# A change to a kernel

A Trainium2 kernel in raw Bass. Each change is traced through the code before it is run; then its result is given, and at the end why.

## The inputs

From the reference program:

~~~python
kernel_name = 'mk_adaln_d2_jaxref_r8_8c3f34'
~~~

The reference program's inputs, by name, type and shape:

~~~text
L0_attn_x: float32 [1, 2048, 128]
L0_attn_Wq: float32 [128, 128]
L0_attn_bq: float32 [128]
L0_attn_Wk: float32 [128, 128]
L0_attn_bk: float32 [128]
L0_attn_Wv: float32 [128, 128]
L0_attn_bv: float32 [128]
L0_ffn_cn_w1: float32 [128, 128]
L0_ffn_cn_b1: float32 [128]
L0_ffn_cn_w2: float32 [128, 64]
L0_ffn_cn_b2: float32 [64]
L0_ffn_cn_w3: float32 [64, 32]
L0_ffn_cn_b3: float32 [32]
L0_ffn_cn_w4: float32 [32, 1]
L0_ffn_cn_b4: float32 [1]
L0_ffn_gc_w1: float32 [128, 64]
L0_ffn_gc_b1: float32 [64]
L0_ffn_gc_w2: float32 [64, 32]
L0_ffn_gc_b2: float32 [32]
L0_ffn_gc_w3: float32 [32, 1]
L0_ffn_gc_b3: float32 [1]
L0_ffn_adaptive_range: float32 [1]
L0_c: float32 [1, 128]
L0_wmod: float32 [128, 768]
L1_attn_W_qkv: float32 [128, 384]
L1_attn_b_qkv: float32 [384]
L1_attn_W_proj: float32 [128, 128]
L1_attn_b_proj: float32 [128]
L1_ffn_w_router: float32 [8, 128]
L1_ffn_w_fc: float32 [8, 64, 128]
L1_ffn_w_proj: float32 [8, 128, 64]
L1_c: float32 [1, 128]
L1_wmod: float32 [128, 768]
~~~

## The kernel

This version passes the check below. Parts that the changes do not touch are left out, as marked.

~~~python
from contextlib import ExitStack
import concourse.bass as bass
from concourse import mybir
P = 128
C = 512
TPC = C // P
ALU = mybir.AluOpType
ACT = mybir.ActivationFunctionType
AX = mybir.AxisListType
F32 = mybir.dt.float32
BF16 = mybir.dt.bfloat16
LN_EPS = 1e-5
# ... lines 13 to 21 left out
def build(nc, x, Wq, bq, Wk, bk, Wv, bv, cn_w1, cn_b1, cn_w2, cn_b2, cn_w3, cn_b3, cn_w4, cn_b4,
          gc_w1, gc_b1, gc_w2, gc_b2, gc_w3, gc_b3, adaptive_range, c0, wmod0,
          W_qkv, b_qkv, W_proj, b_proj, w_router, w_fc, w_proj, c1, wmod1, out):
    _, S, D = x.shape
    T = S // P
    G = S // C
    H2, H3 = cn_w2.shape[1], cn_w3.shape[1]
    assert D == P and H2 == 64 and H3 == 32 and T == 16
    SCALE0 = float(D) ** -0.5
    SCALE1 = float(HEAD_DIM_L1) ** -0.5
    with ExitStack() as ctx:
        def sb(name, shape, dt=F32):
            return ctx.enter_context(nc.sbuf_tensor(name, shape, dt))
        def sem(name):
            return ctx.enter_context(nc.semaphore(name))
# ... lines 37 to 39 left out
        qT = sb("qT", [P, S])
        kT = sb("kT", [P, S])
# ... lines 42 to 48 stand in the diff
        epsilon = sb("epsilon", [P, TPC])
        expert_sel = sb("expert_sel", [EXPERTS, TPC, 2, 64], BF16)
        tie_rank = sb("tie_rank", [P, T, EXPERTS])
# ... lines 52 to 57 stand in the diff
        tanh_c = sb("tanh_c", [P, 2])
# ... lines 59 to 64 stand in the diff
        gate_mag = sb("gate_mag", [P, 3, P])
        gate_row = sb("gate_row", [P, 3, P])
        gcol_sign = sb("gcol_sign", [P, 1])
        gcol_mag = sb("gcol_mag", [P, 1])
        gb0_col = sb("gb0_col", [P, 1])
# ... lines 70 to 116 left out
        mv = sb("mv", [P, 4 * T, 2])
        veps = sb("veps", [P, 4 * T])
# ... lines 119 to 127 stand in the diff
        rinv = sb("rinv", [P, T])
        scores = sb("scores", [P, 2, S])
# ... lines 130 to 132 left out
        mult = sb("mult", [P, S], BF16)
# ... lines 134 to 141 left out
        q1T = qT
        a1 = scores[:, 0, :].rearrange("p (r u t) -> p r u t", r=2, u=2)
        th = scores[:, 1, :].rearrange("p (r u t) -> p r u t", r=2, u=2)
# ... lines 145 to 147 left out
        a2 = sb("a2", [P, 2, C])
        a3 = sb("a3", [2 * H3, 2, C])
        warm = sb("warm", [P, 1])
        lg = sb("lg", [P, T, EXPERTS])
        lgmax = sb("lgmax", [P, T])
        ranked = sb("ranked", [P, T, EXPERTS])
# ... lines 154 to 162 stand in the diff
        b5 = ctx.enter_context(nc.psum_tensor("b5", [P, C], F32))
        b6 = ctx.enter_context(nc.psum_tensor("b6", [P, C], F32))
        b7 = ctx.enter_context(nc.psum_tensor("b7", [P, C], F32))
        bank = [sc4[:, i, :] for i in range(4)] + [b[:, :] for b in (b4, b5, b6, b7)]
# ... lines 167 to 185 stand in the diff
        wmoe_ready = sem("wmoe_ready")
        wvp_psum = sem("wvp_psum")
# ... lines 188 to 195 left out
        side_psum = sem("side_psum")
        side_ready = sem("side_ready")
        lnT_psum = sem("lnT_psum")
        lnT_ready = sem("lnT_ready")
# ... lines 200 to 202 left out
        score_psum = sem("score_psum")
        negmax_ready = sem("negmax_ready")
# ... lines 205 to 207 left out
        attn_psum = sem("attn_psum")
# ... lines 209 to 233 left out
        p1T_ready = sem("p1T_ready")
        attn1_psum = sem("attn1_psum")
# ... lines 236 to 248 left out
        def nchunks(i):
            return (i + TPC) // TPC
        def first_chunk(i):
            return sum(nchunks(j) for j in range(i))
        def width(i, c):
            return min(C, (i + 1) * P - c * C)
        SRING = 4
        REST = ((0, 3), (0, 4), (0, 5), (1, 0), (1, 1), (1, 3), (1, 4))
        KV_RING = (2, 3, 0, 1)
# ... lines 258 to 264 stand in the diff
        ONEHOT_PARTS = ((0, 8), (8, 12), (12, 16))
        def onehot_psum(h):
            a, b = ONEHOT_PARTS[h]
            at = (0, 0, 4 * P)[h]
            return oh_ps[min(h, 1)][0:EXPERTS, at:at + (b - a) * P]
# ... lines 270 to 275 stand in the diff
        out_t = out.rearrange("a (t p) d -> p (a t) d", p=P)
        def col(w):
            return w.rearrange("(p a) -> p a", a=1)
        block = ctx.enter_context(nc.Block())
# ... lines 280 to 292 stand in the diff
            for n in range(3):
                sp.dma_start(bqkv1[:, n:n + 1], col(b_qkv[n * P:(n + 1) * P])).then_inc(ld_l1, 16)
            sp.dma_start(wr_raw[:, :], w_router).then_inc(ld_moe, 16)
            for c in range(TPC):
                sp.dma_start(wfc_raw[:, c, :],
                             w_fc[2 * c:2 * c + 2, :, :].rearrange("u h d -> (u h) d")).then_inc(ld_moe, 16)
            sp.dma_start(wpr_raw[:, :, :], w_proj.rearrange("e d h -> d e h")).then_inc(ld_moe, 16)
            for dst, src in ((w1s[:, :], cn_w1), (w2s[:, :], cn_w2), (g1s[:, :], gc_w1), (g2s[:, :], gc_w2),
                             (g3s[:, :], gc_w3), (w4s[0:H3, :], cn_w4), (w4s[H3:2 * H3, :], cn_w4),
                             (cb1[:, :], col(cn_b1)), (cb2[0:H2, :], col(cn_b2)), (cb2[H2:P, :], col(cn_b2)),
                             (cb3[0:H3, :], col(cn_b3)), (cb3[H3:2 * H3, :], col(cn_b3)),
                             (cb4[:, :], cn_b4.partition_broadcast(P)), (gb1s[:, :], col(gc_b1)),
                             (gb2s[:, :], col(gc_b2)), (gb3s[:, :], gc_b3.partition_broadcast(P)),
                             (arange[:, :], adaptive_range.partition_broadcast(P))):
                sp.dma_start(dst, src).then_inc(ld_ffn0, 16)
            sp.wait_ge(consts_ready, 1)
            for u in range(2):
                sp.dma_start(w3s[u * H2:(u + 1) * H2, u * H3:(u + 1) * H3], cn_w3).then_inc(ld_ffn0, 16)
            for g in range(G):
                sp.wait_ge(out_ready, g + 1)
                sp.dma_start(out_t[:, g * TPC:(g + 1) * TPC, :],
                             xres[:, g * TPC:(g + 1) * TPC, :]).then_inc(stored, 16)
            sp.wait_ge(stored, 16 * G)
        FFN_LOADS = 19
# ... lines 317 to 323 stand in the diff
            pool.memset(epsilon[:, :], LN_EPS)
# ... lines 325 to 351 stand in the diff
                                   pattern=[[-1, 32]], channel_multiplier=1)
            pool.affine_select(out=expert_sel[:, :, :, :], in_=expert_sel[:, :, :, :],
                               compare_op=ALU.not_equal, fill=1.0, base=0,
                               pattern=[[-2, TPC], [-1, 2], [0, 64]],
                               channel_multiplier=1).then_inc(consts_ready, 1)
            pool.wait_ge(bias_row_ready, 1)
            for g in range(G):
                pool.wait_ge(norm_ready, g + 1)
                pool.tensor_tensor(xres[:, g * TPC:(g + 1) * TPC, :], xres[:, g * TPC:(g + 1) * TPC, :],
                                   add0_row[:, :].unsqueeze(1).to_broadcast([P, TPC, P]),
                                   ALU.add).then_inc(res_biased, 1)
# ... lines 363 to 367 left out
            for g in range(G):
                pool.wait_ge(norm_ready, 2 * G + g + 1)
                pool.tensor_tensor(xres[:, g * TPC:(g + 1) * TPC, :], xres[:, g * TPC:(g + 1) * TPC, :],
                                   add1_row[:, :].unsqueeze(1).to_broadcast([P, TPC, P]),
                                   ALU.add).then_inc(res_biased, 1)
# ... lines 373 to 376 left out
                place_query(j, u)
            def last_rstd(g):
# ... lines 379 to 385 stand in the diff
            place_query(0, 0)
            place_query(1, 1)
# ... lines 388 to 398 left out
            last_rstd(G - 1)
        @block.scalar
# ... lines 401 to 410 stand in the diff
            nc.scalar.activation(wqkvT0[:, 0:2, :], bank[0].rearrange("p (n e) -> p n e", n=4)[:, 0:2, :],
                                 ACT.Copy).then_inc(w0T_ready, 1)
            def affine(dst, g, src, layer, shift, scale):
                return nc.scalar.activation(dst[:, g * C:(g + 1) * C], src, ACT.Identity,
                                            bias=modc[:, layer, shift:shift + 1],
                                            scale=modp[:, layer, scale:scale + 1])
            def fetch_side(j):
                act.wait_ge(side_psum, j + 1)
                g, what, src = j // 4, j % 4, side_bank(j)
                if j >= QKV_JOBS:
                    ins = affine(yT, j - QKV_JOBS, src, 0, 3, 4)
                elif what == 0:
                    ins = affine(hT, g, src, 0, 0, 1)
# ... lines 424 to 453 stand in the diff
            def gelu1(r, cyc):
                for u in range(2):
                    act.wait_ge(h1_psum[r], cyc * 2 + (u + 1))
                    nc.scalar.activation(a1[:, r, u, :], bank[2 * r + u], ACT.Gelu, bias=cb1[:, :])\
                  .then_inc(h1_ready[r], 1)
            def gelu2(r, cyc):
                act.wait_ge(h2_psum[r], cyc + 1)
                nc.scalar.activation(a2[:, r, :], bank[4 + r], ACT.Gelu, bias=cb2[:, :]).then_inc(h2_ready[r], 1)
            def gelu3(r, cyc):
                act.wait_ge(h3_psum[r], cyc + 1)
                nc.scalar.activation(a3[:, r, :], bank[4 + r][0:2 * H3, :], ACT.Gelu, bias=cb3[:, :])\
# ... lines 465 to 476 left out
            nc.scalar.activation(g_a1[:, :], bank[5][0:H2, 0:1], ACT.Gelu, bias=gb1s[:, :]).then_inc(gc_ready, 1)
            act.wait_ge(gc_psum, 2)
            nc.scalar.activation(g_a2[:, :], bank[5][0:H3, 0:1], ACT.Gelu, bias=gb2s[:, :]).then_inc(gc_ready, 1)
# ... lines 480 to 497 left out
            def fetch_feature_major(dst, g, src, n):
                nc.scalar.activation(dst[:, g * C:(g + 1) * C], src, ACT.Identity,
                                     bias=bqkv1[:, n:n + 1]).then_inc(kv_ready, 1)
            job = 0
            for g in range(G):
                act.wait_ge(lnT_psum, g + 1)
                affine(hT, g, bank[6 + g % 2], 1, 0, 1).then_inc(lnT_ready, 1)
                for what in range(3 if g == 0 else 2):
                    src = bank[KV_RING[job % 4]]
# ... lines 507 to 510 left out
                    elif what == 1:
                        nc.scalar.activation(v[:, g * TPC:(g + 1) * TPC, :],
                                             src.rearrange("p (t e) -> p t e", t=TPC), ACT.Copy).then_inc(kv_ready, 1)
# ... lines 514 to 518 left out
            def fetch_scores(j, u, c):
                act.wait_ge(s1_psum, j * G + (c + 1))
                nc.scalar.activation(scores[:, u, c * C:(c + 1) * C], bank[c], ACT.Copy).then_inc(s1_ready, 1)
            def sign_scores(j, u):
                act.wait_ge(s1_ready, j * G + G)
                nc.scalar.activation(sign[:, u, 0, :], scores[:, u, :], ACT.Sign, bias=edge_bias[:, 0:1],
                                     scale=SCALE1)
                nc.scalar.activation(sign[:, u, 1, :], scores[:, u, :], ACT.Sign, bias=edge_bias[:, 1:2],
                                     scale=SCALE1).then_inc(signs_ready, 1)
            def attend_act(j, u, scores_too):
                act.wait_ge(bands_done, j + 1)
# ... lines 530 to 541 stand in the diff
                    fetch_scores(j, j, c)
                    if j == 1 and c < G - 1:
# ... lines 544 to 548 left out
            def last_affine(g):
                act.wait_ge(lnT_psum, G + g + 1)
                affine(hT, g, LAST_LN_BANK[g], 1, 3, 4).then_inc(lnT_ready, 1)
# ... lines 552 to 561 left out
            def fetch_onehot(h):
                a, b = ONEHOT_PARTS[h]
                act.wait_ge(ohT_psum, h + 1)
                nc.scalar.activation(ohT[:, a * P:b * P], onehot_psum(h), ACT.Copy).then_inc(ohT_ready, 1)
            for n in range(G * TPC):
                act.wait_ge(fc_psum, n + 1)
                nc.scalar.activation(relu_h[:, n % 2, :], bank[FC_BANK[n % 2]], ACT.Relu).then_inc(relu_ready, 1)
# ... lines 569 to 579 left out
        def _(dve):
            links = [0]
            def link(ins):
                links[0] += 1
                ins.then_inc(dve_chain, 1)
                dve.wait_ge(dve_chain, links[0])
            def nrm_free(n):
                if n < G:
                    dve.wait_ge(side_psum, 4 * n + 1)
                elif n < 2 * G:
                    dve.wait_ge(side_psum, QKV_JOBS + n - G + 1)
                else:
                    dve.wait_ge(lnT_psum, n - 2 * G + 1)
            def ln_stats(n, g):
                for t in range(TPC):
                    last = nc.vector.bn_stats(st[:, n * TPC + t, :], xres[:, g * TPC + t, :])
                link(last)
# ... lines 597 to 599 left out
            def ln_norm(n, g):
                dve.wait_ge(rstd_ready, n + 1)
                if n >= G:
                    nrm_free(n - G)
                for t in range(TPC):
                    k = n * TPC + t
                    last = nc.vector.tensor_scalar(nrm[:, n % G, t, :], xres[:, g * TPC + t, :],
                                                   mv[:, k, 0:1], rstd[:, k:k + 1], ALU.subtract, ALU.mult)
# ... lines 608 to 613 stand in the diff
                                                in1=c_col[:, :], op0=ALU.add, op1=ALU.mult))
            for n in range(2):
# ... lines 616 to 624 stand in the diff
                                                    op0=ALU.add, op1=ALU.mult))
                link(nc.vector.tensor_scalar(mag, mag, GATE_FLOOR, None, ALU.max))
                last = nc.vector.scalar_tensor_tensor(out=out, in0=sgn, scalar=-1.0, in1=mag,
                                                      op0=ALU.add, op1=ALU.mult)
                if done is None:
                    link(last)
                else:
# ... lines 632 to 659 stand in the diff
                nc.vector.tensor_scalar(g3b[:, :], ones[0:H3, :], g3s[:, :], None, ALU.mult)
                nc.vector.tensor_scalar(cb4h[:, :], cb4[:, :], 0.5, None, ALU.mult)
                nc.vector.tensor_scalar(gb3h[:, :], gb3s[:, :], 0.5, None, ALU.mult)
                nc.vector.tensor_scalar(cpl_b[:, :], arange[:, :], 0.3, None, ALU.mult)
                dve.wait_ge(ld_l1, 96)
                nc.vector.tensor_scalar(bv1_b[:, :], ones[:, :], bqkv1[:, 2:3], None, ALU.mult)\
                  .then_inc(ffn_w_ready, 1)
            def later_weights():
# ... lines 668 to 671 left out
                nc.vector.tensor_tensor(wpr[:, :, :], bank[1].rearrange("p (c e) -> p c e", c=TPC),
                                        gate_row[:, 2, :].unsqueeze(1).to_broadcast([P, TPC, P]), ALU.mult)\
                  .then_inc(wmoe_ready, 1)
            def row_max(i):
# ... lines 676 to 691 stand in the diff
                dve.wait_ge(pT_psum, q + 1)
                nc.vector.tensor_copy(pT[:, q % 2, 0:n, :],
                                      bank[5 + q % 2][:, 0:n * P].rearrange("p (t q) -> p t q", t=n))\
                  .then_inc(pT_ready, 1)
            def context_part(k):
                dve.wait_ge(side_ready, QKV_JOBS + k + 1)
# ... lines 698 to 712 stand in the diff
                    later_weights()
                    for k in range(G - 1):
                        context_part(k)
# ... lines 716 to 723 stand in the diff
                                               in1=xres[:, i, :], op0=ALU.mult, op1=ALU.add).then_inc(attn_added, 1)
                if i % TPC == TPC - 1:
                    dve.wait_ge(attn_added, i + 1)
                    ln_stats(G + i // TPC, i // TPC)
            ln_norm(2 * G - 1, G - 1)
# ... lines 729 to 731 left out
            link(nc.vector.reduce_sum(ctx_sum[:, :], ctx_parts[:, :], AX.X))
            nc.vector.tensor_scalar(ctx_mean[:, :], ctx_sum[:, :], 1.0 / S, None, ALU.mult).then_inc(ctx_ready, 1)
            dve.wait_ge(wvp_psum, 1)
            nc.vector.tensor_tensor(wvp1[:, :], bank[4][:, 0:P], gate_row[:, 1, :], ALU.mult)
# ... lines 736 to 742 left out
            base = links[0]
            dve.wait_ge(tw_ready, G)
            def coupling(r, u, cyc):
                dve.wait_ge(th_ready[r], cyc * 2 + (u + 1))
                nc.vector.tensor_scalar(cpl[:, r, u, :], th[:, r, u, :], cpl_b[:, :], cpl_a[:, :],
                                        ALU.mult, ALU.add).then_inc(dve_chain, 1)
            def couple(r, cyc, at):
                for u in range(2):
# ... lines 751 to 755 left out
                    nc.vector.tensor_tensor(loss[:, r, u, :], cpl[:, r, u, :], ys, ALU.mult).then_inc(dve_chain, 1)
                    dve.wait_ge(dve_chain, at + (2 * u + 2))
                    nc.vector.tensor_tensor(ys, ys, gain[:, r, u, :], ALU.add).then_inc(y_ready[r], 1)
# ... lines 759 to 785 left out
            def bands(j, u, at, i=None, t=None):
# ... lines 787 to 802 left out
                nc.vector.tensor_scalar(band_sum[:, 1, :], band[:, 2, :], BAND_STEPS[2], BAND_BASE,
                                        ALU.mult, ALU.add).then_inc(dve_chain, 1)
# ... lines 805 to 823 left out
            def add_attention(i, u, t):
                dve.wait_ge(attn1_psum, i + 1)
                nc.vector.scalar_tensor_tensor(out=attended[:, t, :], in0=bank[6][:, 0:P], scalar=rinv1[:, u:u + 1],
                                               in1=xres[:, bass.ds(i, 1), :].rearrange("p a d -> p (a d)"),
                                               op0=ALU.mult, op1=ALU.add).then_inc(attn1_added, 1)
# ... lines 829 to 838 left out
            base = links[0]
# ... lines 840 to 891 left out
            for g in range(G):
                for c in range(TPC):
# ... lines 894 to 898 left out
                    nc.vector.tensor_tensor(picked[:, n % 2, :], lrelu2[:, n % 2, :], bank[PICK_BANK[n % 2]], ALU.mult)\
# ... lines 900 to 906 left out
        def _(pe):
            mm = nc.tensor.matmul
            tr = nc.tensor.transpose
            def mod_column(dst, n, j):
# ... lines 911 to 926 stand in the diff
                    last = tr(dst[:, t * P:(t + 1) * P], nrm[:, n % G, t, :], ident[:, :])
                return last
            def side_job(j):
                if j > 4:
                    pe.wait_ge(side_ready, j)
                g, what, dst = j // 4, j % 4, side_bank(j)
                if j >= QKV_JOBS:
                    last = ln_transpose(G + j - QKV_JOBS, dst)
                elif what == 0:
                    last = ln_transpose(g, dst)
                elif what == 3:
                    for t in range(TPC):
                        last = mm(dst[:, t * P:(t + 1) * P], hT[:, g * C + t * P:g * C + (t + 1) * P],
                                  wqkvT0[:, 2, :], start=True, stop=True)
                else:
# ... lines 942 to 953 stand in the diff
                mod_row(bank[7][:, 2 * P:3 * P], 1, 5).then_inc(mod_psum, 1)
            def score_chunks(i):
                for c in range(nchunks(i)):
                    q = first_chunk(i) + c
# ... lines 958 to 965 stand in the diff
                if q >= 2:
# ... lines 967 to 979 stand in the diff
                    k = c * TPC + b
                    last = mm(bank[7][:, 0:P], pT[:, q % 2, b, :], v[:, k, :], start=(k == 0), stop=(k == i))
                if c == nchunks(i) - 1:
                    last.then_inc(attn_psum, 1)
            def later_weights():
                pe.wait_ge(ld_l1, 96)
                pe.wait_ge(ld_moe, 96)
                for c in range(TPC):
                    tr(bank[0][:, c * P:(c + 1) * P], wfc_raw[:, c, :], ident[:, :])
                    tr(bank[1][:, c * P:(c + 1) * P],
                       wpr_raw[:, 2 * c:2 * c + 2, :].rearrange("p u h -> p (u h)"), ident[:, :])
# ... lines 991 to 1005 stand in the diff
                    weigh_values(i, c)
# ... lines 1007 to 1010 left out
            def layer1(r, cyc):
                for u in range(2):
                    k = chunk_of(r, u)
                    pe.wait_ge(y_ready[r], cyc * 2 + (u + 1))
                    mm(bank[2 * r + u], w1s[:, :], yT[:, k * C:(k + 1) * C], start=True, stop=True).then_inc(h1_psum[r], 1)
            def twisted(k):
                mm(bank[TWIST_BANK[k]], twist[:, :], yT[:, k * C:(k + 1) * C], start=True, stop=True)\
# ... lines 1018 to 1024 left out
            pe.wait_ge(side_ready, QKV_JOBS + G)
# ... lines 1026 to 1028 left out
            mm(bank[4][:, P:2 * P], bv1_b[:, :], wproj1[:, :], start=True, stop=True).then_inc(wvp_psum, 1)
            pe.wait_ge(ctx_ready, 1)
            mm(bank[5][0:H2, 0:1], g1s[:, :], ctx_mean[:, :], start=True, stop=True).then_inc(gc_psum, 1)
# ... lines 1032 to 1036 left out
            def layer3(r, cyc):
                pe.wait_ge(h2_ready[r], cyc + 1)
                mm(bank[4 + r][0:2 * H3, :], w3s[:, :], a2[:, r, :], start=True, stop=True).then_inc(h3_psum[r], 1)
# ... lines 1040 to 1045 left out
            mm(bank[5][0:H3, 0:1], g2s[:, :], g_a1[:, :], start=True, stop=True).then_inc(gc_psum, 1)
            pe.wait_ge(gc_ready, 2)
            mm(bank[5][:, 0:1], g3b[:, :], g_a2[:, :], start=True, stop=True).then_inc(gc_psum, 1)
# ... lines 1049 to 1061 left out
            def output(g):
                r, u = 1 - g // 2, g % 2
                pe.wait_ge(gain_ready, g + 1)
                for t in range(TPC):
                    dst = bank[FFN_OUT_BANK[g]][:, t * P:(t + 1) * P]
# ... lines 1067 to 1080 left out
            for g in range(G):
# ... lines 1082 to 1084 left out
                if g >= 2:
                    pe.wait_ge(lnT_ready, g - 1)
# ... lines 1087 to 1089 left out
                pe.wait_ge(lnT_ready, g + 1)
                for what in range(3 if g == 0 else 2):
                    dst = bank[KV_RING[job % 4]]
# ... lines 1093 to 1095 left out
                    if what == 1:
                        for t in range(TPC):
                            last = mm(dst[:, t * P:(t + 1) * P], hT[:, g * C + t * P:g * C + (t + 1) * P],
                                      wvp1[:, :], start=True, stop=True)
                    else:
                        last = features(dst, g, 1 if what == 0 else 0)
                    last.then_inc(kv_psum, 1)
            def score_tile(j, u, first=False):
                pe.wait_ge(q1_ready, j + 1)
                for c in range(G):
                    if not first:
                        pe.wait_ge(s1_ready, (j - 1) * G + (c + 1))
                    mm(bank[c], qbuf[:, u, :], kT[:, c * C:(c + 1) * C], start=True, stop=True).then_inc(s1_psum, 1)
# ... lines 1109 to 1133 stand in the diff
                features(bank[(4, 5, 7)[g - 1]], g, 0).then_inc(kv_psum, 1)
            score_tile(1, 1)
            for u in range(2):
                score_tile(2 + u, u)
                attend(u, u, first=(u == 0))
            with pe.Fori(1, T // 2 - 2) as pair:
                for u in range(2):
                    score_tile(pair * 2 + (2 + u), u)
                    attend(pair * 2 + u, u)
# ... lines 1143 to 1153 stand in the diff
                    k = g * TPC + t
                    last = mm(bank[LOGIT_BANK][:, k * EXPERTS:(k + 1) * EXPERTS], hT[:, k * P:(k + 1) * P], wrT[:, :],
                              start=True, stop=True)
                return last
            def expand(n):
                g, c = n // TPC, n % TPC
                mm(bank[FC_BANK[n % 2]], wfcT[:, c, :], hT[:, g * C:(g + 1) * C], start=True, stop=True).then_inc(fc_psum, 1)
            def pick(n):
                g, c = n // TPC, n % TPC
                mm(bank[PICK_BANK[n % 2]], expert_sel[:, c, :, :].rearrange("p u h -> p (u h)"),
                   ohT[:, g * C:(g + 1) * C], start=True, stop=True).then_inc(mask_psum, 1)
# ... lines 1165 to 1180 left out
            ln_transpose(4 * G - 2, LAST_LN_BANK[2]).then_inc(lnT_psum, 1)
# ... lines 1182 to 1191 left out
            pe.wait_ge(p1T_ready, G * T)
            for n in range(G * TPC):
# ... lines 1194 to 1201 left out
                if n == 2:
                    ln_transpose(4 * G - 1, LAST_LN_BANK[3]).then_inc(lnT_psum, 1)
# ... lines 1204 to 1229 left out
~~~

## The check

Each version is built for the chip and then run in the instruction-level simulator with its race detector on. The run must end, and the outputs must be finite and agree with the reference within bounds. A version can fail by a data race, a semaphore race, a deadlock, NaN or inf, wrong values, a read of memory that it has not written, or a refusal by the build. The simulator fills memory that was never written with NaN and refuses most reads of bytes that still belong to an earlier tile. The race detector takes semaphore waits and drains, with what follows from them, as order. Queue order serves between TensorE's matmuls and transposes, except in the row-tile case below; on another engine it does not order a compute instruction's write after an earlier compute instruction's read, whatever the distance. It also counts as data races, when nothing orders them, two engines on one PSUM bank and 32-partition quadrant, reads included; two matmuls from different row tiles of one tiling mode into one bank and quadrant; and two Pool instructions in which different Q7 cores both read or both write the same 16 partitions, the cores being counted from each operand's start partition. A wait on an engine's compute instruction covers its earlier compute instructions. Most reads of SBUF or PSUM bytes last written under another tensor's name are refused, padding included.

## Change 1, to the kernel above

~~~diff
--- before.py
+++ after.py
@@ -42,7 +42,7 @@
         v = sb("v", [P, T, D])
         ident = sb("ident", [P, P])
         identb = sb("identb", [P, P], BF16)
-        causal = sb("causal", [P, P])
+        causal = sb("causal", [P, P], BF16)
         twist = sb("twist", [P, P])
         ones = sb("ones", [P, P])
         neghalf = sb("neghalf", [P, TPC])
@@ -52,6 +52,7 @@
         wqkv0_raw = sb("wqkv0_raw", [P, 3, P])
         wqkvT0 = sb("wqkvT0", [P, 3, P])
         bqk0 = sb("bqk0", [P, 2])
+        bq0_scaled = sb("bq0_scaled", [P, 1])
         wvT0_raw = sb("wvT0_raw", [P, P])
         bv_row = sb("bv_row", [P, P])
         c_col = sb("c_col", [P, 2])
@@ -59,6 +60,7 @@
         silu_col = sb("silu_col", [P, 2])
         silu_b = sb("silu_b", [P, 2, P])
         wmod = sb("wmod", [P, 2, 6 * P])
+        mod_raw = sb("mod_raw", [P, 3, P])
         modc = sb("modc", [P, 2, 6])
         modp = sb("modp", [P, 2, 6])
         gate_sign = sb("gate_sign", [P, 3, P])
@@ -119,9 +121,8 @@
         rstd = sb("rstd", [P, 4 * T])
         nrm = sb("nrm", [P, G, TPC, P])
         probs = sb("probs", [P, 2, S])
-        pT = sb("pT", [P, 2, TPC, P])
+        pT = sb("pT", [P, 4, TPC, P])
         mx = sb("mx", [P, T, G])
-        mrow = sb("mrow", [P, T])
         negmax = sb("negmax", [P, T])
         rs = sb("rs", [P, T, G])
         rsum = sb("rsum", [P, T])
@@ -154,9 +155,10 @@
         best = sb("best", [P, T])
         onehot = sb("onehot", [P, T, EXPERTS], BF16)
         ohT = sb("ohT", [EXPERTS, S], BF16)
-        relu_h = sb("relu_h", [P, 2, C])
-        lrelu2 = sb("lrelu2", [P, 2, C])
-        picked = sb("picked", [P, 2, C])
+        relu_h = scores[:, 0, 0:2 * C].rearrange("p (r t) -> p r t", r=2)
+        lrelu2 = scores[:, 0, 2 * C:4 * C].rearrange("p (r t) -> p r t", r=2)
+        picked = scores[:, 1, 0:2 * C].rearrange("p (r t) -> p r t", r=2)
+        probs0 = [probs[:, 0, :], probs[:, 1, :], scores[:, 0, :]]
         act2 = probs[:, :, :].rearrange("p b (c t) -> p b c t", c=TPC)
         sc4 = ctx.enter_context(nc.psum_tensor("sc4", [P, 4, C], F32))
         b4 = ctx.enter_context(nc.psum_tensor("b4", [P, C], F32))
@@ -167,19 +169,22 @@
         oh_ps = [bank[0].bitcast(BF16), b6[:, :].bitcast(BF16)]
         ld_x = [sem(f"ld_x{g}") for g in range(G)]
         ld_attn0 = sem("ld_attn0")
+        ld_bias0 = sem("ld_bias0")
         ld_c = sem("ld_c")
-        ld_wmod = [sem(f"ld_wmod{n}") for n in range(2)]
+        ld_wmod = [sem(f"ld_wmod{n}") for n in range(3)]
         ld_ffn0 = sem("ld_ffn0")
         ld_l1 = sem("ld_l1")
         ld_moe = sem("ld_moe")
         pool_chain = sem("pool_chain")
         ident_ready = sem("ident_ready")
+        causal_ready = sem("causal_ready")
         consts_ready = sem("consts_ready")
         tanh_c_ready = sem("tanh_c_ready")
         silu_ready = sem("silu_ready")
         w0T_psum = sem("w0T_psum")
         w0T_ready = sem("w0T_ready")
         mod_psum = sem("mod_psum")
+        mod_fetched = sem("mod_fetched")
         mod_ready = sem("mod_ready")
         w1T_psum = sem("w1T_psum")
         wv1T_ready = sem("wv1T_ready")
@@ -258,7 +263,8 @@
         KV_JOBS = 2 * G + 1
         TWIST_BANK = (6, 0, 1, 7)
         FFN_OUT_BANK = (0, 1, 4, 5)
-        LAST_LN_BANK = [bank[b] for b in (7, 7, 0, 7)]
+        TURN_BANK = (4, 5, 7, 4)
+        LAST_LN_BANK = [bank[b] for b in (5, 7, 0, 7)]
         LOGIT_BANK = 1
         FC_BANK = (2, 3)
         PICK_BANK = (5, 0)
@@ -270,6 +276,11 @@
         QKV_JOBS = 4 * G
         def chunk_of(r, u):
             return 2 * (1 - r) + u
+        def tiles_ahead(i):
+            if i + 2 < 2 * TPC:
+                return [i + 2]
+            return [i + 1] if 2 * TPC <= i + 1 < T else []
+        SIDE_STEPS = QKV_JOBS + G - 1 - 5
         def side_bank(j):
             return bank[4 + j] if j < 4 else bank[4]
         x_t = x.rearrange("a (t p) d -> p (a t) d", p=P)
@@ -280,13 +291,15 @@
         @block.sync
         def _(sp):
             sp.dma_start(xres[:, 0:TPC, :], x_t[:, 0:TPC, :]).then_inc(ld_x[0], 16)
-            sp.dma_start(wmod[:, 0, :], wmod0).then_inc(ld_wmod[0], 16)
+            sp.dma_start(wmod[:, 0, 0:3 * P], wmod0[:, 0:3 * P]).then_inc(ld_wmod[0], 16)
             for n, w in enumerate((Wq, Wk, Wv)):
                 sp.dma_start(wqkv0_raw[:, n, :], w).then_inc(ld_attn0, 16)
-            sp.dma_start(wmod[:, 1, :], wmod1).then_inc(ld_wmod[1], 16)
             for g in range(1, G):
                 sp.dma_start(xres[:, g * TPC:(g + 1) * TPC, :],
                              x_t[:, g * TPC:(g + 1) * TPC, :]).then_inc(ld_x[g], 16)
+                if g == 1:
+                    sp.dma_start(wmod[:, 0, 3 * P:6 * P], wmod0[:, 3 * P:6 * P]).then_inc(ld_wmod[1], 16)
+                    sp.dma_start(wmod[:, 1, :], wmod1).then_inc(ld_wmod[2], 16)
             sp.dma_start(wqkv1[:, :, :], W_qkv.rearrange("d (n e) -> d n e", n=3)).then_inc(ld_l1, 16)
             sp.dma_start(wproj1[:, :], W_proj).then_inc(ld_l1, 16)
             sp.dma_start(bproj_row[:, :], b_proj.partition_broadcast(P)).then_inc(ld_l1, 16)
@@ -317,7 +330,6 @@
         @block.gpsimd
         def _(pool):
             pool.memset(ident[:, :], 0.0)
-            pool.memset(causal[:, :], 0.0)
             pool.memset(ones[:, :], 1.0)
             pool.memset(edge_bias[:, 0:1], -BAND_EDGES[2])
             pool.memset(edge_bias[:, 1:2], -BAND_EDGES[3])
@@ -325,27 +337,29 @@
             pool.memset(neghalf[:, :], -0.5).then_inc(pool_chain, 1)
             pool.wait_ge(pool_chain, 1)
             pool.affine_select(out=ident[:, :], in_=ident[:, :], compare_op=ALU.not_equal, fill=1.0,
+                               base=0, pattern=[[-1, P]], channel_multiplier=1).then_inc(ident_ready, 1)
+            pool.memset(causal[:, :], 0.0)
+            pool.memset(identb[:, :], 0.0).then_inc(pool_chain, 1)
+            pool.wait_ge(pool_chain, 2)
+            pool.affine_select(out=identb[:, :], in_=identb[:, :], compare_op=ALU.not_equal, fill=1.0,
                                base=0, pattern=[[-1, P]], channel_multiplier=1)
             pool.affine_select(out=causal[:, :], in_=causal[:, :], compare_op=ALU.is_ge, fill=MASKED,
-                               base=0, pattern=[[-1, P]], channel_multiplier=1).then_inc(ident_ready, 1)
+                               base=0, pattern=[[-1, P]], channel_multiplier=1).then_inc(causal_ready, 1)
             def ln_rstd(ph, g):
                 n = ph * G + g
                 s = slice(n * TPC, (n + 1) * TPC)
                 pool.wait_ge(stats_ready, n + 1)
                 pool.tensor_scalar(veps[:, s], mv[:, s, 1], LN_EPS, None, ALU.add).then_inc(pool_chain, 1)
-                pool.wait_ge(pool_chain, n + (2 if ph == 0 else 3))
+                pool.wait_ge(pool_chain, n + (3 if ph == 0 else 4))
                 pool.tensor_tensor(rstd[:, s], veps[:, s], neghalf[:, :], ALU.pow).then_inc(rstd_ready, 1)
             for g in range(G):
                 ln_rstd(0, g)
             pool.memset(w3s[:, :], 0.0)
-            pool.memset(identb[:, :], 0.0)
             pool.memset(twist[:, :], 0.0)
             for e in range(EXPERTS):
                 pool.memset(tie_rank[:, :, e:e + 1], float(EXPERTS - e))
             pool.memset(expert_sel[:, :, :, :], 0.0).then_inc(pool_chain, 1)
-            pool.wait_ge(pool_chain, 2 + G)
-            pool.affine_select(out=identb[:, :], in_=identb[:, :], compare_op=ALU.not_equal, fill=1.0,
-                               base=0, pattern=[[-1, P]], channel_multiplier=1)
+            pool.wait_ge(pool_chain, 3 + G)
             for j0, src, sgn in ((0, 64, 1.0), (32, 96, -1.0), (64, 0, -1.0), (96, 32, 1.0)):
                 pool.affine_select(out=twist[:, j0:j0 + 32], in_=twist[:, j0:j0 + 32],
                                    compare_op=ALU.not_equal, fill=sgn, base=-src,
@@ -379,7 +393,7 @@
                 s = slice(3 * T, 3 * T + TPC)
                 pool.wait_ge(stats_ready, g + (3 * G + 1))
                 pool.tensor_tensor(veps[:, s], mv[:, s, 1], epsilon[:, :], ALU.add).then_inc(pool_chain, 1)
-                pool.wait_ge(pool_chain, g + (3 * G + 3))
+                pool.wait_ge(pool_chain, g + (3 * G + 4))
                 pool.tensor_tensor(rstd[:, s], veps[:, s], neghalf[:, :], ALU.pow).then_inc(rstd_ready, 1)
                 pool.tensor_copy(xres[:, bass.ds(g * TPC, TPC), :], attended[:, :, :]).then_inc(res_biased, 1)
             pool.wait_ge(kv_ready, 3)
@@ -401,10 +415,11 @@
         def _(act):
             act.dma_start(c_col[:, 0:1], c0.rearrange("a p -> p a")).then_inc(ld_c, 16)
             act.dma_start(c_col[:, 1:2], c1.rearrange("a p -> p a")).then_inc(ld_c, 16)
-            act.dma_start(bqk0[:, 0:1], col(bq)).then_inc(ld_attn0, 16)
-            act.dma_start(bqk0[:, 1:2], col(bk)).then_inc(ld_attn0, 16)
-            act.dma_start(bv_row[:, :], bv.partition_broadcast(P)).then_inc(ld_attn0, 16)
+            act.dma_start(bqk0[:, 0:1], col(bq)).then_inc(ld_bias0, 16)
+            act.dma_start(bqk0[:, 1:2], col(bk)).then_inc(ld_bias0, 16)
+            act.dma_start(bv_row[:, :], bv.partition_broadcast(P)).then_inc(ld_bias0, 16)
             act.wait_ge(ident_ready, 1)
+            nc.scalar.activation(warm[:, :], ones[:, 0:1], ACT.Tanh)
             act.wait_ge(ld_c, 32)
             nc.scalar.activation(tanh_c[:, :], c_col[:, :], ACT.Tanh, scale=0.5).then_inc(tanh_c_ready, 1)
             act.wait_ge(w0T_psum, 1)
@@ -424,30 +439,38 @@
                 elif what == 3:
                     ins = nc.scalar.activation(v[:, g * TPC:(g + 1) * TPC, :],
                                                src.rearrange("p (t e) -> p t e", t=TPC), ACT.Copy)
+                elif what == 1:
+                    ins = nc.scalar.activation(qT[:, g * C:(g + 1) * C], src, ACT.Identity,
+                                               bias=bq0_scaled[:, :], scale=SCALE0)
                 else:
-                    ins = nc.scalar.activation((qT, kT)[what - 1][:, g * C:(g + 1) * C], src, ACT.Identity,
-                                               bias=bqk0[:, what - 1:what])
+                    ins = nc.scalar.activation(kT[:, g * C:(g + 1) * C], src, ACT.Identity, bias=bqk0[:, 1:2])
                 ins.then_inc(side_ready, 1)
             act.wait_ge(mod_ready, 1)
             for j in range(4):
                 fetch_side(j)
             def exp_tile(i):
                 act.wait_ge(negmax_ready, i + 1)
-                if i >= 2:
-                    act.wait_ge(attn_psum, i - 1)
+                if i >= 3:
+                    act.wait_ge(attn_psum, i - 2)
                 for c in range(nchunks(i)):
                     w = width(i, c)
-                    nc.scalar.activation(probs[:, i % 2, c * C:c * C + w],
+                    nc.scalar.activation(probs0[i % 3][:, c * C:c * C + w],
                                          bank[(first_chunk(i) + c) % SRING][:, 0:w], ACT.Exp,
-                                         bias=negmax[:, i:i + 1], scale=SCALE0,
+                                         bias=negmax[:, i:i + 1],
                                          accum_out=rs[:, i, c:c + 1]).then_inc(exp_done, 1)
             exp_tile(0)
-            for i in range(T):
-                if i == T - 4:
-                    act.wait_ge(mod_ready, 2)
-                if i < T - 1:
-                    fetch_side(4 + i)
-                    exp_tile(i + 1)
+            exp_tile(1)
+            fetch_side(4)
+            act.wait_ge(mod_psum, 2)
+            nc.scalar.activation(mod_raw[:, :, :], bank[7][:, 0:3 * P].rearrange("p (n e) -> p n e", n=3), ACT.Copy)\
+              .then_inc(mod_fetched, 1)
+            for i in range(T - 1):
+                if i == 2:
+                    act.wait_ge(mod_ready, 3)
+                if i < SIDE_STEPS:
+                    fetch_side(5 + i)
+                for j in tiles_ahead(i):
+                    exp_tile(j)
             def fetch_twisted(k):
                 act.wait_ge(tw_psum, k + 1)
                 nc.scalar.activation(vT[:, k * C:(k + 1) * C], bank[TWIST_BANK[k]], ACT.Copy).then_inc(tw_ready, 1)
@@ -530,12 +553,15 @@
                 nc.scalar.activation(probs[:, u, :], probs[:, u, :], ACT.Exp, bias=negmax1[:, u:u + 1],
                                      scale=BAND_UNIT * SCALE1, accum_out=rsum1[:, u:u + 1]).then_inc(exp1_done, 1)
                 for c in range(G):
-                    if scores_too:
-                        fetch_scores(j + 2, u, c)
+                    if scores_too and c in (0, 2):
+                        fetch_scores(j + 2, u, c // 2)
+                    if scores_too and c == G - 1:
+                        fetch_scores(j + 2, u, 2)
                     act.wait_ge(p1T_psum, j * G + (c + 1))
-                    nc.scalar.activation(pT[:, c % 2, :, :], bank[4 + c % 2].rearrange("p (t q) -> p t q", t=TPC),
+                    nc.scalar.activation(pT[:, c, :, :], bank[TURN_BANK[c]].rearrange("p (t q) -> p t q", t=TPC),
                                          ACT.Copy).then_inc(p1T_ready, 1)
                 if scores_too:
+                    fetch_scores(j + 2, u, G - 1)
                     sign_scores(j + 2, u)
             for j in range(2):
                 for c in range(G):
@@ -608,6 +634,7 @@
                 last.then_inc(norm_ready, 1)
             dve.wait_ge(ld_x[0], 16)
             ln_stats(0, 0)
+            ln_norm(0, 0)
             dve.wait_ge(tanh_c_ready, 1)
             dve.wait_ge(ident_ready, 1)
             link(nc.vector.scalar_tensor_tensor(out=silu_col[:, :], in0=tanh_c[:, :], scalar=1.0,
@@ -616,9 +643,6 @@
                 last = nc.vector.tensor_scalar(silu_b[:, n, :], ones[:, :], silu_col[:, n:n + 1], 0.5,
                                                ALU.mult, ALU.mult)
             last.then_inc(silu_ready, 1)
-            dve.wait_ge(w0T_ready, 1)
-            link(nc.vector.tensor_copy(wvT0_raw[:, :], bank[0][:, 2 * P:3 * P]))
-            ln_norm(0, 0)
             def gate(out, sgn, mag, src, done=None):
                 link(nc.vector.tensor_scalar(sgn, src, 0.0, 2.0, ALU.is_ge, ALU.mult))
                 link(nc.vector.scalar_tensor_tensor(out=mag, in0=sgn, scalar=-1.0, in1=src,
@@ -632,28 +656,31 @@
                     last.then_inc(done, 1)
             dve.wait_ge(mod_psum, 1)
             nc.vector.tensor_copy(modc[:, 0, 0:2], bank[1][:, 0:2])
-            nc.vector.tensor_scalar(modp[:, 0, 0:2], bank[1][:, 0:2], 1.0, None, ALU.add)
+            nc.vector.tensor_scalar(modp[:, 0, 0:2], bank[1][:, 0:2], 1.0, None, ALU.add).then_inc(mod_ready, 1)
+            dve.wait_ge(ld_bias0, 48)
+            nc.vector.tensor_scalar(bq0_scaled[:, :], bqk0[:, 0:1], SCALE0, None, ALU.mult)
+            dve.wait_ge(w0T_ready, 1)
+            link(nc.vector.tensor_copy(wvT0_raw[:, :], bank[0][:, 2 * P:3 * P]))
             gate(gate_row[:, 0, :], gate_sign[:, 0, :], gate_mag[:, 0, :], bank[2][:, 0:P])
             nc.vector.tensor_tensor(wqkvT0[:, 2, :], wvT0_raw[:, :], gate_row[:, 0, :], ALU.mult)\
               .then_inc(mod_ready, 1)
             for g in range(1, G):
                 dve.wait_ge(ld_x[g], 16)
                 ln_stats(g, g)
-            dve.wait_ge(ld_attn0, 96)
             nc.vector.tensor_tensor(add0_row[:, :], bv_row[:, :], gate_row[:, 0, :], ALU.mult)\
               .then_inc(bias_row_ready, 1)
             for g in range(1, G):
                 ln_norm(g, g)
             def other_modulation():
-                dve.wait_ge(mod_psum, 2)
+                dve.wait_ge(mod_fetched, 1)
                 for dst, one in ((modc, 0.0), (modp, 1.0)):
-                    nc.vector.tensor_scalar(dst[:, 0, 3:6], bank[7][:, 0:3], one, None, ALU.add)
-                    nc.vector.tensor_scalar(dst[:, 1, 0:2], bank[7][:, 3:5], one, None, ALU.add)
-                    nc.vector.tensor_scalar(dst[:, 1, 3:5], bank[7][:, 5:7], one, None, ALU.add)
-                gate(gb0_col[:, :], gcol_sign[:, :], gcol_mag[:, :], bank[7][:, 2:3])
+                    nc.vector.tensor_scalar(dst[:, 0, 3:6], mod_raw[:, 0, 0:3], one, None, ALU.add)
+                    nc.vector.tensor_scalar(dst[:, 1, 0:2], mod_raw[:, 0, 3:5], one, None, ALU.add)
+                    nc.vector.tensor_scalar(dst[:, 1, 3:5], mod_raw[:, 0, 5:7], one, None, ALU.add)
+                gate(gb0_col[:, :], gcol_sign[:, :], gcol_mag[:, :], mod_raw[:, 0, 2:3])
                 nc.vector.tensor_scalar(gb0_diag[:, :], ident[:, :], gb0_col[:, :], None, ALU.mult)
                 gate(gate_row[:, 1:3, :], gate_sign[:, 1:3, :], gate_mag[:, 1:3, :],
-                     bank[7][:, P:3 * P].rearrange("p (n e) -> p n e", n=2), mod_ready)
+                     mod_raw[:, 1:3, :], mod_ready)
             def net_weights():
                 dve.wait_ge(ld_ffn0, 16 * FFN_LOADS)
                 nc.vector.tensor_scalar(w4b[:, :], ones[0:2 * H3, :], w4s[:, :], None, ALU.mult)
@@ -676,16 +703,13 @@
                 n = nchunks(i)
                 for c in range(n):
                     q = first_chunk(i) + c
-                    w = width(i, c)
                     dve.wait_ge(score_psum, q + 1)
-                    s = bank[q % SRING]
-                    if c == n - 1:
-                        link(nc.vector.tensor_tensor(s[:, w - P:w], s[:, w - P:w], causal[:, :], ALU.add))
-                    last = nc.vector.reduce_max(mx[:, i, c:c + 1], s[:, 0:w], AX.X)
-                link(last)
-                link(nc.vector.reduce_max(mrow[:, i:i + 1], mx[:, i, 0:n], AX.X))
-                nc.vector.tensor_scalar(negmax[:, i:i + 1], mrow[:, i:i + 1], -SCALE0, None, ALU.mult)\
-                  .then_inc(negmax_ready, 1)
+                    last = nc.vector.tensor_reduce((negmax[:, i:i + 1] if n == 1 else mx[:, i, c:c + 1]),
+                                                   bank[q % SRING][:, 0:width(i, c)], AX.X, ALU.max, negate=(n == 1))
+                if n > 1:
+                    link(last)
+                    last = nc.vector.tensor_reduce(negmax[:, i:i + 1], mx[:, i, 0:n], AX.X, ALU.max, negate=True)
+                last.then_inc(negmax_ready, 1)
             def fetch_pT(i, c):
                 q = first_chunk(i) + c
                 n = width(i, c) // P
@@ -698,15 +722,17 @@
                 nc.vector.reduce_sum(ctx_parts[:, k:k + 1], yT[:, k * C:(k + 1) * C], AX.X)\
                   .then_inc(y_ready[1 - k // 2], 1)
             row_max(0)
-            other_modulation()
+            row_max(1)
             for i in range(T):
                 n = nchunks(i)
                 for c in range(min(2, n)):
                     fetch_pT(i, c)
-                if i + 1 < T:
-                    row_max(i + 1)
+                for j in tiles_ahead(i):
+                    row_max(j)
                 for c in range(2, n):
                     fetch_pT(i, c)
+                if i == 0:
+                    other_modulation()
                 if i == 3:
                     net_weights()
                 if i == T - 1:
@@ -716,8 +742,9 @@
                 if i >= TPC and i % TPC == 0:
                     ln_norm(G + i // TPC - 1, i // TPC - 1)
                 dve.wait_ge(exp_done, first_chunk(i + 1))
-                link(nc.vector.reduce_sum(rsum[:, i:i + 1], rs[:, i, 0:n], AX.X))
-                link(nc.vector.reciprocal(rinv[:, i:i + 1], rsum[:, i:i + 1]))
+                if n > 1:
+                    link(nc.vector.reduce_sum(rsum[:, i:i + 1], rs[:, i, 0:n], AX.X))
+                link(nc.vector.reciprocal(rinv[:, i:i + 1], rsum[:, i:i + 1] if n > 1 else rs[:, i, 0:1]))
                 dve.wait_ge(attn_psum, i + 1)
                 dve.wait_ge(res_biased, i // TPC + 1)
                 nc.vector.scalar_tensor_tensor(out=xres[:, i, :], in0=bank[7][:, 0:P], scalar=rinv[:, i:i + 1],
@@ -911,16 +938,16 @@
                 return mm(dst, wmod[:, n, j * P:(j + 1) * P], silu_b[:, n, 0:1], start=True, stop=True)
             def mod_row(dst, n, j):
                 return mm(dst, silu_b[:, n, :], wmod[:, n, j * P:(j + 1) * P], start=True, stop=True)
-            pe.wait_ge(ident_ready, 1)
-            pe.wait_ge(ld_attn0, 96)
-            for n in range(3):
-                last = tr(bank[0][:, n * P:(n + 1) * P], wqkv0_raw[:, n, :], ident[:, :])
-            last.then_inc(w0T_psum, 1)
             pe.wait_ge(silu_ready, 1)
             pe.wait_ge(ld_wmod[0], 16)
             mod_column(bank[1][:, 0:1], 0, 0)
             mod_column(bank[1][:, 1:2], 0, 1)
             mod_row(bank[2][:, 0:P], 0, 2).then_inc(mod_psum, 1)
+            pe.wait_ge(ident_ready, 1)
+            pe.wait_ge(ld_attn0, 48)
+            for n in range(3):
+                last = tr(bank[0][:, n * P:(n + 1) * P], wqkv0_raw[:, n, :], ident[:, :])
+            last.then_inc(w0T_psum, 1)
             def ln_transpose(n, dst):
                 pe.wait_ge(norm_ready, n + 1)
                 for t in range(TPC):
@@ -942,12 +969,15 @@
                     last = mm(dst, wqkvT0[:, what - 1, :], hT[:, g * C:(g + 1) * C], start=True, stop=True)
                 last.then_inc(side_psum, 1)
             side_job(0)
-            pe.wait_ge(mod_ready, 1)
+            pe.wait_ge(w0T_ready, 1)
             pe.wait_ge(side_ready, 1)
-            for j in range(1, 4):
-                side_job(j)
+            side_job(1)
+            side_job(2)
+            pe.wait_ge(mod_ready, 2)
+            side_job(3)
             def mod_rest():
                 pe.wait_ge(ld_wmod[1], 16)
+                pe.wait_ge(ld_wmod[2], 16)
                 for k, (n, j) in enumerate(REST):
                     mod_column(bank[7][:, k:k + 1], n, j)
                 mod_row(bank[7][:, P:2 * P], 1, 2)
@@ -958,8 +988,12 @@
                     w = width(i, c)
                     if q >= SRING:
                         pe.wait_ge(exp_done, q - SRING + 1)
-                    mm(bank[q % SRING][:, 0:w], qT[:, i * P:(i + 1) * P], kT[:, c * C:c * C + w],
-                       start=True, stop=True).then_inc(score_psum, 1)
+                    diagonal = c == nchunks(i) - 1
+                    last = mm(bank[q % SRING][:, 0:w], qT[:, i * P:(i + 1) * P], kT[:, c * C:c * C + w],
+                              start=True, stop=not diagonal)
+                    if diagonal:
+                        last = mm(bank[q % SRING][:, w - P:w], identb[:, :], causal[:, :], start=False, stop=True)
+                    last.then_inc(score_psum, 1)
             def transpose_probs(i, c):
                 q = first_chunk(i) + c
                 pe.wait_ge(exp_done, q + 1)
@@ -967,13 +1001,13 @@
                     pe.wait_ge(pT_ready, q - 1)
                 for b in range(width(i, c) // P):
                     last = tr(bank[5 + q % 2][:, b * P:(b + 1) * P],
-                              probs[:, i % 2, c * C + b * P:c * C + (b + 1) * P], ident[:, :])
+                              probs0[i % 3][:, c * C + b * P:c * C + (b + 1) * P], ident[:, :])
                 last.then_inc(pT_psum, 1)
             def weigh_values(i, c):
                 q = first_chunk(i) + c
                 pe.wait_ge(pT_ready, q + 1)
                 if c == 0 and i == 0:
-                    pe.wait_ge(mod_ready, 2)
+                    pe.wait_ge(mod_fetched, 1)
                 if c == 0 and i >= 1:
                     pe.wait_ge(attn_added, i)
                 for b in range(width(i, c) // P):
@@ -991,15 +1025,19 @@
                 tr(bank[2][:, 0:P], wqkv1[:, 2, :], ident[:, :])
                 tr(bank[2][:, P:P + EXPERTS], wr_raw[:, :], ident[0:EXPERTS, 0:EXPERTS]).then_inc(w1T_psum, 1)
             pe.wait_ge(side_ready, 4)
+            pe.wait_ge(causal_ready, 1)
             score_chunks(0)
+            score_chunks(1)
+            side_job(4)
             mod_rest()
             for i in range(T):
                 n = nchunks(i)
                 for c in range(min(2, n)):
                     transpose_probs(i, c)
-                if i < T - 1:
-                    side_job(4 + i)
-                    score_chunks(i + 1)
+                if i < SIDE_STEPS:
+                    side_job(5 + i)
+                for j in tiles_ahead(i):
+                    score_chunks(j)
                 for c in range(n):
                     if i == T - 1 and c == n - 1:
                         later_weights()
@@ -1109,25 +1147,26 @@
             def attend(j, u, first=False):
                 pe.wait_ge(exp1_done, j + 1)
                 def turn(c):
-                    if not (first and c < 2):
-                        pe.wait_ge(p1T_ready, j * G + (c - 1))
+                    if c == 0 and not first:
+                        pe.wait_ge(p1T_ready, j * G)
+                    if c == G - 1:
+                        pe.wait_ge(p1T_ready, j * G + 1)
                     for b in range(TPC):
-                        last = tr(bank[4 + c % 2][:, b * P:(b + 1) * P],
+                        last = tr(bank[TURN_BANK[c]][:, b * P:(b + 1) * P],
                                   probs[:, u, c * C + b * P:c * C + (b + 1) * P], ident[:, :])
                     last.then_inc(p1T_psum, 1)
-                turn(0)
-                turn(1)
+                for c in range(G - 1):
+                    turn(c)
                 for c in range(G):
                     pe.wait_ge(p1T_ready, j * G + (c + 1))
                     if c == 0 and not first:
                         pe.wait_ge(attn1_added, j)
                     for b in range(TPC):
                         k = c * TPC + b
-                        last = mm(bank[6][:, 0:P], pT[:, c % 2, b, :], v[:, k, :], start=(k == 0), stop=(k == T - 1))
-                    if c == G - 1:
-                        last.then_inc(attn1_psum, 1)
-                    elif c + 2 < G:
-                        turn(c + 2)
+                        last = mm(bank[6][:, 0:P], pT[:, c, b, :], v[:, k, :], start=(k == 0), stop=(k == T - 1))
+                    if c == 0:
+                        turn(G - 1)
+                last.then_inc(attn1_psum, 1)
             pe.wait_ge(kv_ready, KV_JOBS)
             score_tile(0, 0, first=True)
             for g in range(1, G):
@@ -1143,11 +1182,9 @@
             for j in range(T - 4, T - 1):
                 if j + 2 < T:
                     score_tile(j + 2, j % 2)
-                if j == T - 2:
-                    pe.wait_ge(lnT_ready, G + 1)
+                attend(j, j % 2)
                 if j > T - 4:
                     ln_transpose(3 * G + j - (T - 3), LAST_LN_BANK[j - (T - 3)]).then_inc(lnT_psum, 1)
-                attend(j, j % 2)
             def logits(g):
                 pe.wait_ge(lnT_ready, G + g + 1)
                 for t in range(TPC):
~~~

### Trace

1. Hunks in order.
- `causal` becomes bf16.
- New tensors `bq0_scaled` [128,1] and `mod_raw` [128,3,128]. `pT` gets four slots and `mrow` goes.
- `relu_h`, `lrelu2` and `picked` move into `scores`; `probs0` is three row buffers, the third being `scores[:, 0, :]`.
- New semaphores `ld_bias0`, `causal_ready`, `mod_fetched`, and a third `ld_wmod`.
- `TURN_BANK`, `LAST_LN_BANK`, `tiles_ahead` and `SIDE_STEPS` change or appear.
- SP splits the `wmod` load.
- Pool builds `identb` early and raises its chain constants by one.
- ACT: bias DMAs count on `ld_bias0`, a warming Tanh is added, q is scaled at fetch, exp uses three slots, and `mod_raw` is fetched from bank 7.
- ACT: `attend_act` spreads its score fetches.
- DVE: `ln_norm(0, 0)` moves up, `mod_ready` gains an earlier increment, `row_max` drops the mask addition, and `other_modulation` reads `mod_raw`.
- PE: modulation runs before the weight transposes, the mask is added by a bf16 matmul, layer 1 turns use banks 4, 5, 7, 4, and a `lnT_ready` wait goes.

2. Pool chain. Increments: `neghalf` makes 1, `identb` memset makes 2, `ln_rstd(0, 0)` makes 3. Its wait is n+3 = 3. After four of these the count is 6; `expert_sel` makes 7, and the wait is 3+G = 7. Phase 1 starts at n=4 with wait 8, matching. `last_rstd(0)`: 7+8 = 15 before, 16 after, and the wait is 12+4 = 16. The counts agree.

3. Mask matmul. The first matmul has `start=True` over `[0:w]`, then `mm(bank[..][:, w - P:w], identb, causal, start=False, stop=True)`. The Trainium skill's PSUM page says a matmul sets the bits of its columns and one without the first flag adds where they are set. Columns w-128..w were just set, so the mask adds. The identity times `causal` puts query on the partition, as the scores have it. Both operands are bf16 in SBUF. PE waits for `causal_ready`, which sits after the `identb` select on Pool; a wait covers earlier Pool instructions.

4. `mod_ready` counts. Increment 1 now hangs on `nc.vector.tensor_scalar(modp[:, 0, 0:2], ...)`, 2 on the `wqkvT0[:, 2, :]` product, 3 at the end of `other_modulation`. Before, 1 hung on the product. Every reader leaning on 1 therefore gets less. ACT does `act.wait_ge(mod_ready, 1)` and then runs `fetch_side(0..3)`. PE's old wait of 1 before jobs 1 to 3 is now `pe.wait_ge(w0T_ready, 1)`, and `mod_ready` 2 is waited only before `side_job(3)`.

5. Fetch 0: reads `modc[:, 0, 0:1]` and `modp[:, 0, 1:2]`, both at or before increment 1 on DVE. Covered.

6. Fetch 1: `activation(qT..., src, ACT.Identity, bias=bq0_scaled[:, :], scale=SCALE0)`. Does anything order this after the write? DVE's order is: `modp` with increment 1, `dve.wait_ge(ld_bias0, 48)`, then `tensor_scalar(bq0_scaled[:, :], bqk0[:, 0:1], SCALE0, ...)` with no increment. So the write comes after increment 1. ACT's other wait is `side_psum` 2, from PE's `side_job(1)`.
 PE reached that through `silu_ready`, `ld_wmod[0]`, `ident_ready`, `ld_attn0` 48, `norm_ready` 1, `w0T_ready` 1 and `side_ready` 1. `silu_ready` and `norm_ready` 1 are earlier on DVE; `w0T_ready` and `side_ready` are ACT's own; the rest are DMA and Pool. None comes from DVE after the write. The first DVE increment following it is the link on `wvT0_raw`, waited only by DVE, then the gate chain, then `mod_ready` 2, which PE needs only for job 3. The read of `bq0_scaled` is unordered with its write.

7. Fetch 2: reads `bqk0[:, 1:2]`, written by an ACT-issued DMA that counts on `ld_bias0`. The only printed wait on `ld_bias0` is DVE's. Before, these DMAs counted into `ld_attn0` and PE waited 96 before `w0T_psum`, so ACT inherited them. Now PE waits 48 on three SP loads only. `side_psum` 3 brings nothing from DVE beyond step 6. Issuing a DMA from the same queue is not its completion, so this read is unordered as well. Fetch 3 comes after PE's `mod_ready` 2, too late for both.

8. Would the read see unwritten bytes first? The three bias DMAs are issued at kernel start and are small. ACT's fetch 1 comes after LN, modulation, the weight transposes, job 0, fetch 0 and job 1. In time the bias is very likely written before it is read, so values would look right and only the race detector objects.

9. Layer 0 schedule. `tiles_ahead`: 0→2, 5→7, 6→none, 7→8, 14→15; with tiles 0 and 1 up front each appears once. Side jobs: 0..4, then 5..18 for i<14. Tile 4 is scored at i=2 after `side_job(7)`, which waited `side_ready` 7, so jobs 5 and 6 are fetched. Tile 8 at i=7 follows job 12, covering 9 and 10. Slot reuse: `exp_tile(3)` waits `attn_psum` 1, which is tile 0. The score ring waits `exp_done` q-3. No cycle appears: exp of tile i+2 needs attention only through tile i-1.

10. Bank 7: `mod_rest` writes it after `side_ready` 4, ACT copies it, and `weigh_values(0, 0)` waits `mod_fetched` 1. Banks 0 to 2: the DVE reads precede `mod_ready` 2, waited by PE before `score_chunks(0)`. Ordered.

11. Layer 1 turns: turn 3 reuses bank 4 after `p1T_ready` jG+1, the copy of turn 0. The four `pT` slots are rewritten after transposes that follow the previous tile's matmuls in PE order. Bank 5 holds LN tile group 0 after `attend(13)`, and `attend(14)` writes it again with the `lnT_ready` wait gone; ACT's place for `last_affine(0)` is in left-out lines, so this stays open.

12. Aliases on `scores`: the MoE pieces come after layer 1's last bands, all under the same tensor name, with 1024 columns each inside 2048. No fault shows in the printed lines.

13. Weighing. Steps 6 and 7 give two accesses that no wait orders, on every schedule, at the very start of layer 0; step 11's open place is later and only possible. An unwritten read would need the bias load to be very late, which is unlikely. The forecast is a data race between DVE's write of `bq0_scaled` (and the DMA into `bqk0`) and ACT's bias reads.

Verdict before the run: it fails with a data race (chance of passing: 4 in 100).

### Result

The version failed with a data race.

~~~text
RaceCondition: Single-core race (core 0)
READ(bq0_scaled) without proper synchronization with prior op WRITE(bq0_scaled) which is DVE instruction #18, but this READ is only synchronized with DVE instructions through #17.
Prior Instruction I-855 : DVE TensorScalarPtr wait:S[ld_bias0]>=48 out=[dt.float32@bq0_scaled_set:[[1, 128], [1, 1]]] in=[dt.float32@bqk0_set:[[2, 128], [1, 1]], 0.08838834764831845] op0=AluOpType.mult reverse0=False op1=AluOpType.bypass reverse1=False apply_transpose=False is_tensor_scalar_addr=False is_scalar_tensor_tensor=False is_tensor_tensor_scan=False negate_second_output=False 
Current Instruction I-334 : ACT Activation wait:S[side_psum]>=2 out=[dt.float32@qT_set:[[2048, 128], [1, 512]]] in=[dt.float32@b5_set:[[512, 128], [1, 512]], dt.float32@bq0_scaled_set:[[1, 128], [1, 1]], 0.08838834764831845, 0] func=ActivationFunctionType.Identity  update:S[side_ready]++1
~~~

## Trying a fix

Steps 6 and 7 found it: DVE #18 is the `bq0_scaled` write, and ACT's `side_psum`>=2 read is covered only through #17. The repair must put that write and the `ld_bias0` wait before `mod_ready` 1; moving the increment there also mends fetch 2's `bqk0` read.

~~~diff
--- before.py
+++ after.py
@@ -657,7 +657,7 @@
             dve.wait_ge(mod_psum, 1)
             nc.vector.tensor_copy(modc[:, 0, 0:2], bank[1][:, 0:2])
-            nc.vector.tensor_scalar(modp[:, 0, 0:2], bank[1][:, 0:2], 1.0, None, ALU.add).then_inc(mod_ready, 1)
+            nc.vector.tensor_scalar(modp[:, 0, 0:2], bank[1][:, 0:2], 1.0, None, ALU.add)
             dve.wait_ge(ld_bias0, 48)
-            nc.vector.tensor_scalar(bq0_scaled[:, :], bqk0[:, 0:1], SCALE0, None, ALU.mult)
+            nc.vector.tensor_scalar(bq0_scaled[:, :], bqk0[:, 0:1], SCALE0, None, ALU.mult).then_inc(mod_ready, 1)
             dve.wait_ge(w0T_ready, 1)
             link(nc.vector.tensor_copy(wvT0_raw[:, :], bank[0][:, 2 * P:3 * P]))
~~~

ACT's existing wait for `mod_ready` 1 now covers `modc`, `modp`, `bq0_scaled` and, through DVE's wait, the three bias loads. The increments still total three, and `ld_bias0` depends only on DMAs that ACT issued first, so no cycle arises. The remaining risk is a hidden second fault, mainly the dropped `lnT_ready` wait on bank 5, whose ACT reader stands in left-out lines. A pass is the likelier outcome. Chance of passing: 77 in 100.

The patched version passed the check.

The pass confirms that `mod_ready` 1 on the `bq0_scaled` write orders ACT's bias reads; the patched version was not run on a chip. It cures the fault. Fetch 0, which needs neither bias, now also waits for the bias loads; a separate semaphore on the `bq0_scaled` write, waited before fetch 1, would spare fetch 0 that wait, so the repair need not sit before `mod_ready` 1 as the try says; that form was not run. The forecast puts bank 5's ACT reader in left-out lines, but `affine(hT, g, LAST_LN_BANK[g], 1, 3, 4)` is printed; only the call's place is left out.

## Why change 1 failed

The rule comes from the check's text: a wait on an engine's compute instruction covers its earlier compute instructions, not later ones. Before the change, PE's wait for all six `ld_attn0` loads led to ACT through `w0T_psum`, and the query bias was read straight from its DMA, with no DVE step between.

The Trainium skill's overview calls engines independent and unsynchronized access to the same memory a real hazard, so a chip is exposed: a late bias DMA holds DVE while ACT reads an unwritten bias. How often that would happen is not run.

The trace in hindsight. Step 6 decided it, with the reported pair and cause. Step 7's second unordered read, `bqk0[:, 1:2]` in job 2, is not named by the message; the printed waits support it, and the patched version orders it through DVE's `ld_bias0` wait, which now precedes the increment. Step 8's guess that values would look right is not run. Step 11 left bank 5 open on left-out lines; the patch does not touch it, and the patched version shows that the check accepts it. Step 12 also rested partly on left-out lines, and that pass supports it in the simulator.

To carry over. When a semaphore increment is moved to an earlier instruction, or a load is moved to a new semaphore, list each reader, the engine that issued the load included, and check that every operand it reads is written at or before an increment that one of its waits covers, directly or through another engine.
